# A change to a kernel

A Trainium2 kernel in raw Bass. Each change is traced through the code before it is run; then its result is given, and at the end why.

## The inputs

From the reference program:

~~~python
kernel_name = 'mk_seq_preln_d4_jaxref_r8_d91d40'
~~~

The reference program's inputs, by name, type and shape:

~~~text
L0_attn_x: float32 [4, 512, 128]
L0_attn_w_qkv: float32 [384, 128]
L0_attn_w_o: float32 [128, 128]
L0_ffn_q_node_w: float32 [15, 128]
L0_ffn_q_node_b: float32 [15]
L0_ffn_q_w1: float32 [16, 128, 64]
L0_ffn_q_b1: float32 [16, 64]
L0_ffn_q_w2: float32 [16, 64, 128]
L0_ffn_q_b2: float32 [16, 128]
L0_ffn_k_node_w: float32 [15, 128]
L0_ffn_k_node_b: float32 [15]
L0_ffn_k_w1: float32 [16, 128, 64]
L0_ffn_k_b1: float32 [16, 64]
L0_ffn_k_w2: float32 [16, 64, 128]
L0_ffn_k_b2: float32 [16, 128]
L0_ffn_v_node_w: float32 [15, 128]
L0_ffn_v_node_b: float32 [15]
L0_ffn_v_w1: float32 [16, 128, 64]
L0_ffn_v_b1: float32 [16, 64]
L0_ffn_v_w2: float32 [16, 64, 128]
L0_ffn_v_b2: float32 [16, 128]
L1_attn_Wq: float32 [128, 128]
L1_attn_Wk: float32 [128, 128]
L1_attn_Wv: float32 [128, 128]
L1_attn_Wout: float32 [128, 128]
L1_attn_bout: float32 [128]
L1_ffn_router_w: float32 [128, 16]
L1_ffn_router_b: float32 [16]
L1_ffn_w_gate: float32 [16, 128, 176]
L1_ffn_w_up: float32 [16, 128, 176]
L1_ffn_w_down: float32 [16, 176, 128]
L1_ffn_sw_gate: float32 [128, 176]
L1_ffn_sw_up: float32 [128, 176]
L1_ffn_sw_down: float32 [176, 128]
L2_attn_in_proj_w: float32 [256, 128]
L2_attn_conv_w: float32 [128, 1, 4]
L2_attn_conv_b: float32 [128]
L2_attn_x_proj_w: float32 [33, 128]
L2_attn_dt_proj_w: float32 [128, 1]
L2_attn_dt_proj_b: float32 [128]
L2_attn_A_log: float32 [128, 16]
L2_attn_out_proj_w: float32 [128, 128]
L2_ffn_Wg: float32 [128, 8]
L2_ffn_W1: float32 [8, 128, 256]
L2_ffn_W2: float32 [8, 128, 256]
L2_ffn_W3: float32 [8, 256, 128]
L3_attn_W_in: float32 [128, 128]
L3_attn_b_in: float32 [128]
L3_attn_W_gx: float32 [128, 128]
L3_attn_b_gx: float32 [128]
L3_attn_W_ga: float32 [128, 128]
L3_attn_b_ga: float32 [128]
L3_attn_a_param: float32 [128]
L3_attn_W_out: float32 [128, 128]
L3_attn_b_out: float32 [128]
L3_ffn_weight: float32 [8, 128, 128]
L3_ffn_bias: float32 [8, 128]
L3_ffn_router_weight: float32 [8, 128]
L3_ffn_router_bias: float32 [8]
~~~

## The kernel

This version passes the check below. Parts that the changes do not touch are left out, as marked.

~~~python
from contextlib import ExitStack
import numpy as np
import concourse.bass as bass
from concourse import mybir
F32 = mybir.dt.float32
BF16 = mybir.dt.bfloat16
U32 = mybir.dt.uint32
ALU = mybir.AluOpType
ACT = mybir.ActivationFunctionType
AX = mybir.AxisListType
P = 128
D = 128
NB, S = 4, 512
TT = S // P
NT = NB * TT
NTOK = NB * S
# ... lines 17 to 28 left out
E1, F1, K1 = 16, 176, 2
F1R = F1 - P
CAP = int(np.ceil(1.25 * NTOK * K1 / E1))
NPAIR = E1 // 2
PT = 2 * CAP // P
# ... lines 34 to 39 left out
def shape_constants():
    bf = mybir.dt.np(BF16)
    eye = np.eye(P, dtype=np.float32)
# ... lines 43 to 48 left out
        for step in range(DEPTH):
# ... lines 50 to 61 left out
        for row in range(P):
# ... lines 63 to 69 left out
    before = np.triu(np.ones((P, P), np.float32), 1)
# ... lines 71 to 77 left out
def build(nc, a, out):
    with ExitStack() as ctx:
        held = {}
        ctx.enter_context(nc.allow_non_contiguous_dma(reason="a bias goes one element to a partition"))
        def sb(name, shape, dt=F32):
            return ctx.enter_context(nc.sbuf_tensor("sb_" + name, shape, dt))
        def sem(name):
            if name not in held:
                held[name] = ctx.enter_context(nc.semaphore(name))
            return held[name]
        psum = ctx.enter_context(nc.psum_tensor("psum", [P, 8, S], F32))
        x = sb("x", [P, NB, S])
        h = sb("h", [P, NB, S])
        eye, center, mean, ones = (sb(n, [P, P]) for n in ("eye", "center", "mean", "ones"))
        sumspread, before, iota = sb("sumspread", [P, P]), sb("before", [P, P], BF16), sb("iota", [P, 16])
        row_of = sb("row_of", [P, K1, NT])
        row_at = sb("row_at", [P, 2, PT], U32)
        ones_b = sb("ones_b", [P, P], BF16)
        eye_b = sb("eye_b", [P, P], BF16)
# ... lines 97 to 102 left out
        wT = sb("wT", [P, 12, D])
# ... lines 104 to 111 left out
        b2 = sb("b2", [P, 3, D])
        node_b = sb("node_b", [P, 1])
        woT = sb("woT", [P, GROUPS, D])
        bout1 = sb("bout1", [P, 1])
        router1, router1_row = sb("router1", [P, E1]), sb("router1_row", [P, E1])
        shared_gate_up = sb("shared_gate_up", [P, 2 * P])
# ... lines 118 to 124 stand in the diff
        wconv = sb("wconv", [P, DCONV, D])
        conv_diag = sb("conv_diag", [P, DCONV, P])
        ygate = sb("ygate", [P, S])
# ... lines 128 to 133 left out
        w_3 = sb("w_3", [P, 4, D])
# ... lines 135 to 137 left out
        w_e3 = sb("w_e3", [P, E3, D])
        bias3 = sb("bias3", [P, D])
# ... lines 140 to 144 left out
        def view(at, n, dt=F32):
            return scr[:, at:at + n] if dt is F32 else scr[:, at:at + n].bitcast(dt)
# ... lines 147 to 149 left out
        wraw = view(4096, 12 * D).rearrange("p (n d) -> p n d", n=12)
        rows = view(8192, NB * TT * D).rearrange("p (t d) -> p t d", d=D)
# ... lines 152 to 178 left out
        def by_expert(at):
            return view(at, NT * E1).rearrange("p (t e) -> p t e", t=NT)
# ... lines 181 to 187 left out
        def wide_by_expert(n, tiles, dt=F32, width=E1):
            at = 2 * NT * ROW + n
            size = tiles * width if dt is not BF16 else tiles * width // 2
            block = WIDE[:, at:at + size]
            return (block if dt is F32 else block.bitcast(dt)).rearrange("p (t e) -> p t e", t=tiles)
        def wide_by_choice(n, dt=F32):
            at = 2 * NT * ROW + 1664 + n * K1 * NT
            block = WIDE[:, at:at + K1 * NT]
            return (block if dt is F32 else block.bitcast(dt)).rearrange("p (k t) -> p k t", k=K1)
# ... lines 197 to 208 left out
        def tiles_of(part):
            return slice(part[0] * TT, (part[-1] + 1) * TT)
        gathered = view(6208, 2 * NT * D).rearrange("p (t k d) -> p t k d", t=NT, k=K1)
# ... lines 212 to 221 stand in the diff
        def batches(at):
            return view(at, NB * S).rearrange("p (b s) -> p b s", b=NB)
# ... lines 224 to 229 left out
        spare_q, spare_k = (t[:].rearrange("p h s -> p (h s)").bitcast(F32) for t in (qstack, kstack))
# ... lines 231 to 234 left out
        stacked_parts = [kstack[:].rearrange("p h s -> p (h s)")[:, (10 + n) * S:(11 + n) * S] for n in range(PARTS)]
# ... lines 236 to 251 left out
        expert_in = nc.dram_tensor("expert_in", [E1 * CAP, ROW], F32, kind="Internal").ap()
        expert_out = nc.dram_tensor("expert_out", [K1 * NTOK, D], F32, kind="Internal").ap()
        x_ready, ln_done = sem("x_ready"), sem("ln_done")
        LOADED2 = 16 * (4 + PARTS * (NB - 1))
        GTILES = 4 * TT
# ... lines 257 to 263 stand in the diff
        spread2_loaded = [(group, NB * (STACKS if group in stacked else 16 * PARTS)) for group in stacked + max_stacked]
        pick_rows3 = nc.dram_tensor("pick_rows3", [NB, E3, S], BF16, kind="Internal").ap()
# ... lines 266 to 279 left out
        PARTS3 = ((0, 1), (2,), (3,))
        OUT_BANKS = (7, 7, 7, 6)
# ... lines 282 to 308 stand in the diff
            sp.dma_start(eye[:], a["c_eye"]).then_inc(sem("input_loaded"), 16)
            xr = a["L0_attn_x"].rearrange("b (t p) d -> p (b t) d", p=P)
# ... lines 311 to 314 left out
            square = {WV0: a["L0_attn_w_qkv"][2 * D:3 * D, :], WO0: a["L0_attn_w_o"], WQ1: a["L1_attn_Wq"], WK1: a["L1_attn_Wk"],
                      WV1: a["L1_attn_Wv"], WO1: a["L1_attn_Wout"], WX2: a["L2_attn_in_proj_w"][0:D, :],
                      WZ2: a["L2_attn_in_proj_w"][D:2 * D, :], WOUT2: a["L2_attn_out_proj_w"], WSSM: a["L2_attn_x_proj_w"],
# ... lines 318 to 320 left out
            for f, name in enumerate(TREES):
# ... lines 322 to 327 left out
            for f, name in enumerate(TREES):
# ... lines 329 to 331 left out
            for half, group in enumerate(("trees_loaded", "trees_rest")):
                ls, cs = (slice(half * n // 2, (half + 1) * n // 2) for n in (LEAVES, HCH))
                for f, name in enumerate(TREES):
                    load(group, w1[f].rearrange("p (l h) -> p l h", h=LEAF_W)[:, ls, :],
                         a[f"L0_ffn_{name}_w1"].rearrange("l d h -> d l h")[:, ls, :])
                for f, name in enumerate(TREES):
                    load(group, w2[f][:, cs, :], a[f"L0_ffn_{name}_w2"].rearrange("(c t) h o -> (t h) c o", t=2)[:, cs, :])
            for f, name in enumerate(TREES):
                load("trees_rest", b2[32 * f:32 * f + LEAVES, f, :], a[f"L0_ffn_{name}_b2"])
            load("attn1_loaded", sumspread[:], a["c_sumspread"])
            sp.wait_ge(sem("cleared"), N_CLEARED)
# ... lines 343 to 356 left out
            for n in range(4):
                sp.dma_start(result[n], blank[:, 0:8 * D]).then_inc(sem("result_cleared"), 16)
# ... lines 359 to 372 left out
            for n in range(4):
                sp.dma_start(table[n], blank).then_inc(sem("table_cleared"), 16)
# ... lines 375 to 385 left out
            def stack(b, g):
                hs = slice(4 * g, 4 * g + 4)
                for j in range(PARTS):
                    rows_j = slice(PARTS * DH * j, PARTS * DH * (j + 1))
                    sp.dma_start(qstack[rows_j, hs, :], q_bounce[hs].rearrange("h i d s -> (i d) h s")).then_inc(stacked[g], 16)
                    for i in range(PARTS):
                        r = DH * (PARTS * j + i)
                        sp.dma_start(kstack[r:r + DH, hs, :], k_bounce[hs, j].rearrange("h d s -> d h s")).then_inc(stacked[g], 16)
            def stack_maxima(b, g):
                n = GROUPS * b + g
                sp.wait_ge(sem("max_rows_ready"), n + 1)
                for i in range(PARTS):
                    sp.dma_start(qstack[96 + i:97 + i, 4 * g:4 * g + 4, :],
                                 max_rows[4 * i:4 * i + 4, g % 2, :]).then_inc(max_stacked[g], 16)
            def stack_batch(b, first, last):
                for g in range(GROUPS):
                    n = GROUPS * b + g
                    if g == 0 or not last:
# ... lines 404 to 406 left out
                    if g < GROUPS - 1 or not last:
                        stack_maxima(*((b, g + 1) if g < GROUPS - 1 else (b + 1, 0)))
                    if g == 0 and not last:
                        bounce(b + 1)
            pair_in = expert_in.rearrange("(q t p) d -> q p t d", q=NPAIR, t=PT)
            choice_rows = expert_out.rearrange("(k t p) d -> p t k d", k=K1, p=P)
# ... lines 413 to 424 stand in the diff
                load_down(q)
            bounce(0)
# ... lines 427 to 430 left out
            with sp.Fori(1, NB - 1) as b:
                stack_batch(b, False, False)
            stack_batch(NB - 1, False, True)
            sp.wait_ge(sem("scattered"), 16 * K1 * NT)
            for q in range(2):
# ... lines 436 to 447 stand in the diff
            for b in range(NB):
                for k in range(K1):
                    ts = slice(b * TT, (b + 1) * TT)
# ... lines 451 to 456 left out
            for b in range(1, NB):
                rows_of = slice(BATCH_ROWS * b, BATCH_ROWS * (b + 1))
                for n, part in enumerate(stacked_parts):
                    sp.dma_start(wparts[BATCH_ROWS * n:BATCH_ROWS * (n + 1), b, :], part[rows_of, :]).then_inc(sem("ffn2_loaded"), 16)
            for n in range(NB * E2):
                b, e = divmod(n, E2)
# ... lines 463 to 469 left out
            for b in range(NB):
# ... lines 471 to 475 left out
                for k in range(2):
                    es = slice(k * E3 // 2, (k + 1) * E3 // 2)
# ... lines 478 to 482 left out
                sp.dma_start(orr[:, b * TT:(b + 1) * TT, :], rows[:, b * TT:(b + 1) * TT, :]).then_inc(sem("stored"), 16)
            sp.wait_ge(sem("stored"), 16 * NB)
# ... lines 485 to 491 stand in the diff
            for n, (t, value) in enumerate(clears):
                if n >= 1:
                    pool.wait_ge(sem("cleared"), n)
                pool.memset(t, value).then_inc(sem("cleared"), 1)
            pool.wait_ge(sem("cleared"), N_CLEARED - 1)
            pool.memset(v32[:, :, :, DH], 1.0).then_inc(sem("cleared"), 1)
            pool.wait_ge(sem("result_cleared"), 64)
            pool.memset(blank_rows[:, :, D], SKIP).then_inc(sem("blank_marked"), 1)
            pool.wait_ge(setup, SETUP.index("row_numbers") + 1)
            pool.wait_ge(sem("table_cleared"), 64)
            pool.wait_ge(sem("exp1"), NB * GROUPS * GTILES - GTILES // 2)
            for p, part in enumerate(PARTS1):
                for b in part:
                    ts = slice(b * TT, (b + 1) * TT)
                    pool.wait_ge(sem("h_rows_ready"), b + 1)
                    nc.gpsimd.tensor_copy(h_rows[1][:, ts, 0:D], h_rows[0][:, ts, 0:D]).then_inc(sem("rows_doubled"), 1)
# ... lines 508 to 510 left out
                pool.wait_ge(setup, SETUP.index(f"places1_{p}") + 1)
                for t in range(NT)[tiles_of(part)]:
                    for k in range(K1):
                        nc.gpsimd.indirect_dma_start(
                            out=expert_in, out_offset=bass.IndirectOffsetOnAxis(ap=scatter_at[:, k, t:t + 1], axis=0),
                            in_=h_rows[k][:, t, :], in_offset=None, bounds_check=E1 * CAP - 1,
                            oob_is_err=False).then_inc(sem("scattered"), 16)
            nc.gpsimd.tensor_tensor(x[:, NB - 1, :], x[:, NB - 1, :], h[:, NB - 1, :], ALU.add).then_inc(sem("h_added"), 1)
# ... lines 519 to 525 stand in the diff
                        oob_is_err=False).then_inc(y_stored[q % 2], 16)
            def drive_states(b, begin):
                for n in range(NSTATE):
                    pool.wait_ge(sem("b_spread"), b * NSTATE + n + 1)
                    if n >= RB or not begin:
# ... lines 531 to 542 left out
        def _(pe):
            def bank(n, m=S):
                return psum[:, n, 0:m]
            def mm(out_, w, r, start=True, stop=True, **kw):
                return nc.tensor.matmul(out_, w, r, start=start, stop=stop, **kw)
# ... lines 548 to 617 left out
            def up(b, c):
# ... lines 619 to 628 left out
                for f in range(3):
                    rr = slice(32 * f, 32 * f + 32)
                    mm(bank(f), offpath[rr, c, :], gates[rr, b % 2, :], False, True, tile_position=(32 * f, 0)).then_inc(sem("hidden0"), 1)
            def down(b, c):
                for f in range(3):
                    pe.wait_ge(*hid_done(b, 3 * c + f))
                    if c == 0 and b >= 1:
                        pe.wait_ge(sem("qkv0_ready"), 3 * (b - 1) + f + 1)
                    acts = hidden[:, c % 2, f, :]
                    if f < 2:
                        m = mm(bank(3 + f), w2[f][:, c, :], acts, c == 0, False)
                    else:
                        for t in range(TT):
                            m = mm(psum[:, 5, t * D:(t + 1) * D], acts[:, t * P:(t + 1) * P], w2[f][:, c, :],
                                   c == 0 and t == 0, False, skip_group_check=True)
                    if c < HCH - 1:
                        continue
                    if f == 0:
                        pe.wait_ge(sem("path_ready"), 2 * b + 2)
                    if f < 2:
                        m = mm(bank(3 + f), b2[:, f, :], leaf, False, True)
                    else:
                        for t in range(TT):
                            m = mm(psum[:, 5, t * D:(t + 1) * D], leaf[:, t * P:(t + 1) * P], b2[:, f, :],
                                   False, t == TT - 1, skip_group_check=True)
                    m.then_inc(sem("tree_out"), 1)
# ... lines 655 to 725 left out
            def score_for_max(b, g, i, first):
# ... lines 727 to 732 left out
                mm(bank(MAX_BANKS[i % 4]), qstack[0:96, 4 * g + j, t * P:(t + 1) * P], kstack[0:96, 4 * g + j, :]).then_inc(sem("scores1"), 1)
# ... lines 734 to 740 left out
            def score(b, g, i, first):
# ... lines 742 to 747 left out
                mm(bank(2 + i % 2), kstack[:, 4 * g + j, kt * P:(kt + 1) * P], qstack[:, 4 * g + j, :]).then_inc(sem("scoresT1"), 1)
# ... lines 749 to 784 left out
            def count1(p, at):
                ts = tiles_of(PARTS1[p])
                n = ts.stop - ts.start
                pe.wait_ge(setup, SETUP.index(f"chosen1_{p}") + 1)
# ... lines 789 to 795 left out
            def attend_batch(b, first, last):
                def route_beside(g, kt):
# ... lines 798 to 816 left out
                    elif (g, kt) == (3, 0):
                        pe.wait_ge(setup, SETUP.index("places1_0") + 1)
                        score1(1, 0)
                        turn_h(2, 4)
                def beside(g, kt):
# ... lines 822 to 836 left out
                    elif (g, kt) == (0, 3) and not first:
                        pe.wait_ge(*((setup, SETUP.index("logits1_0") + 1) if last else (sem("kparts_ready"), b + 2)))
# ... lines 839 to 853 left out
                    elif (g, kt) == (2, 1):
                        pe.wait_ge(*((sem("h_rows_ready"), 2) if last else (sem("vtok_ready"), b + 2)))
# ... lines 856 to 868 left out
                    elif (g, kt) == (3, 1):
                        pe.wait_ge(*((sem("sums_logged"), n - 1) if last else (sem("max_rows_ready"), n + 2)))
# ... lines 871 to 876 left out
                for g in range(GROUPS):
                    begin = first and g == 0
# ... lines 879 to 893 left out
            pe.wait_ge(setup, SETUP.index("eye_b") + 1)
# ... lines 895 to 942 left out
            def shared_up_hi(b):
                mm(psum[0:HI + F1R, SHARED_BANKS[b % 2][2], :], shared_hi[:], h[:, b, :]).then_inc(sem("shared_up"), 1)
            def shared_out(b):
# ... lines 946 to 948 left out
                mm(bank(7), shared_down[:, 0, :], shared_hid[b % 2][0], True, False)
                mm(bank(7), shared_down[:, 1, :], shared_hid[b % 2][1], False, True).then_inc(sem("shared_out"), 1)
            pe.wait_ge(setup, SETUP.index("chosen1_1") + 1)
# ... lines 952 to 959 left out
            pe.wait_ge(setup, SETUP.index("places1_1") + 1)
            score1(2, 1)
            turn_h(NB - 1, 7)
            pe.wait_ge(setup, SETUP.index("logits1_2") + 1)
# ... lines 964 to 972 left out
            def score_tokens(w, n, at, row=None):
                if row is not None:
                    mm(psum[:, at, 0:NT * n].rearrange("p (t e) -> p t e", t=NT), ones[:],
                       row[:].unsqueeze(1).broadcast_to([P, NT, n]), True, False, skip_group_check=True)
                for t in range(NT):
# ... lines 978 to 1021 stand in the diff
            N2LN = NB * ATTN2
            def turn_back(b):
# ... lines 1024 to 1026 left out
                for t in range(TT):
                    m = nc.tensor.transpose(psum[:, 6 + b % 2, t * P:(t + 1) * P], gathered[:, b * TT + t, 0, :], eye[:])
# ... lines 1029 to 1042 left out
            def convolve(b, begin=0, end=DCONV):
                pe.wait_ge(ln_done, N2LN + b + 1)
                for back in range(begin, end):
# ... lines 1046 to 1065 left out
            pe.wait_ge(setup, SETUP.index("wconv") + 1)
# ... lines 1067 to 1106 left out
            def add_state(i):
                pe.wait_ge(sem("read_ready"), i + 1)
                mm(bank(6), eye[:], read[:, i % 2, :], i % NSTATE == 0, i % NSTATE == NSTATE - 1).then_inc(sem("y_added"), 1)
# ... lines 1110 to 1313 left out
        def _(act):
            def bank(n, m=S):
                return psum[:, n, 0:m]
            def f(out_, in_, func, **kw):
                return nc.scalar.activation(out_, in_, func, **kw)
# ... lines 1319 to 1347 left out
            for k in range(3):
                act.wait_ge(sem("w_turned"), k + 1)
                f(wT[:, 4 * k:4 * k + 4, :], bank(4 + k).rearrange("p (n d) -> p n d", n=4), ACT.Copy).then_inc(sem("wT_ready"), 1)
            layer_norm(ATTN0)
            act.wait_ge(sem("attn0_mm"), 1)
            f(value_sum[:], psum[:, 0, 0:NB], ACT.Copy).then_inc(sem("attn0_out"), 1)
            act.wait_ge(sem("attn0_mm"), 2)
            f(attn0[:], psum[:, 1, 0:NB], ACT.Copy).then_inc(sem("attn0_out"), 1)
# ... lines 1356 to 1358 left out
            def copy_vT(b, at=6):
                act.wait_ge(sem("qkv1_done"), 3 * b + 3)
                f(vT1, bank(at), ACT.Copy).then_inc(sem("vT_ready"), 1)
# ... lines 1362 to 1365 left out
            def copy_trees(b):
                for t, dst in enumerate((qT0, kT0, v0)):
                    act.wait_ge(sem("tree_out"), 3 * b + t + 1)
                    f(dst, bank(3 + t), ACT.Copy).then_inc(sem("qkv0_ready"), 1)
# ... lines 1370 to 1375 left out
            def copy_turned(b, t, at):
                act.wait_ge(sem("probs_turned0"), b * TT + t + 1)
                f(probsT0[:, :, t * P:(t + 1) * P], bank(at).rearrange("p (k q) -> p k q", k=TT),
                  ACT.Copy).then_inc(sem("probsT0"), 1)
# ... lines 1380 to 1411 left out
            def copy_max_rows(b, g):
# ... lines 1413 to 1416 left out
                f(max_rows[0:4 * PARTS, g % 2, :], psum[0:4 * PARTS, 6, :], ACT.Copy).then_inc(sem("max_rows_ready"), 1)
            def copy_heads(b, g):
# ... lines 1419 to 1422 left out
                f(head_raw, bank(HEADS_BANK), ACT.Copy).then_inc(sem("head_raw_ready"), 1)
# ... lines 1424 to 1431 left out
            def exp_router(p):
                ts = tiles_of(PARTS1[p])
                act.wait_ge(setup, SETUP.index(f"logits1_{p}") + 1)
                f(prob_r[:, ts, :], prob_r[:, ts, :], ACT.Exp).then_inc(sem("act_setup"), 1)
            def copy_h_rows(b, at):
                act.wait_ge(sem("h_turned"), b + 1)
                f(h_rows[0][:, b * TT:(b + 1) * TT, 0:D], bank(at).rearrange("p (t d) -> p t d", t=TT), ACT.Copy).then_inc(sem("h_rows_ready"), 1)
            def route_beside(g, kt):
                if (g, kt) == (0, 2):
                    exp_router(0)
                if (g, kt) == (1, 2):
                    act.wait_ge(setup, SETUP.index("row_numbers") + 1)
# ... lines 1444 to 1454 left out
            def exp_batch(b, first, last):
                for g in range(GROUPS):
                    n = GROUPS * b + g
                    begin = first and g == 0
                    for kt in range(TT):
                        for j in range(4):
                            i = 4 * kt + j
                            act.wait_ge(sem("scoresT1"), n * GTILES + i + 1)
                            if j == 0 and (kt >= 2 or not begin):
                                act.wait_ge(sem("keys_added"), n * TT + kt - 1)
                            f(expT[:, kt % 2, j, :], bank(2 + i % 2), ACT.Exp).then_inc(sem("exp1"), 1)
                        if kt == 0 and not begin:
                            copy_heads(*((b, g - 1) if g >= 1 else (b - 1, GROUPS - 1)))
                        if kt == (1 if g == 2 else 0) and (g < GROUPS - 1 or not last):
                            copy_max_rows(*((b, g + 1) if g < GROUPS - 1 else (b + 1, 0)))
                        if kt == 2 and g == 1 and not last:
                            copy_vT(b + 1)
                        if kt == (3, 1, 2, 1)[g] and not begin:
                            invert_sums(*((b, g - 1) if g >= 1 else (b - 1, GROUPS - 1)))
                        if last:
                            route_beside(g, kt)
                        if (g, kt) == (3, 2) and not first and not last:
                            center_and_square_one(FFN1, b - 1, MISC_BANK)
                        if (g, kt) == (3, 3) and not first and not last:
# ... lines 1479 to 1487 left out
            def shared_gates(b):
# ... lines 1489 to 1491 left out
                lo, _, hi = ((0, 4, 5), (2, 3, 1))[b % 2]
                f(shared_act0, bank(lo), ACT.Silu).then_inc(sem("shared_gate"), 1)
                f(shared_act1[HI:HI + F1R], psum[0:F1R, hi, :], ACT.Silu).then_inc(sem("shared_gate"), 1)
            shared_gates(0)
            nc.scalar.preload_act_table_set(LOG_EXP)
            exp_router(2)
# ... lines 1498 to 1520 stand in the diff
            act.wait_ge(setup, SETUP.index("a_neg") + 1)
            def conv_silu(b):
                act.wait_ge(sem("conv_ready"), b + 1)
                f(xconv[:, b, :], bank((4, 5, 0, 1)[b]), ACT.Silu, bias=conv_b[:]).then_inc(sem("xconv_ready"), 1)
            def gate_silu(b):
                act.wait_ge(sem("z_done"), b + 1)
                f(zgate[:, b, :], bank(2 + b % 2), ACT.Silu).then_inc(sem("zgate_ready"), 1)
# ... lines 1528 to 1548 left out
            for b in range(NB):
                conv_silu(b)
                gate_silu(b)
                if b == NB - 2:
                    take_step_size(0)
                    f(bc_raw, psum[0:2 * NSTATE, 7, :], ACT.Copy).then_inc(sem("dtv_ready"), 1)
# ... lines 1555 to 1569 left out
            def take_b(i):
# ... lines 1571 to 1573 left out
                f(bcast_b[:, i % RB, :], bank(i % 2), ACT.Copy).then_inc(sem("b_spread"), 1)
# ... lines 1575 to 1599 left out
            def copy_weights2(b):
                act.wait_ge(sem("weights_turned2"), b + 1)
                f(turned2[0:E2, b, :], psum[0:E2, 6, :], ACT.Copy).then_inc(sem("turned2_ready"), 1)
            def silu2(n):
# ... lines 1604 to 1606 left out
                f(gact2[:, n % UP2, :], bank(2 * (n % UP2)), ACT.Silu).then_inc(sem("gact2_ready"), 1)
# ... lines 1608 to 1625 left out
            def decays3(b):
                if b == 0:
                    act.wait_ge(setup, SETUP.index("apar_8") + 1)
# ... lines 1629 to 1642 left out
            def copy_rows4(b, at):
                act.wait_ge(sem("rows3_turned"), b + 1)
                f(chosen_rows[0:E3, b, :], psum[0:E3, at, :], ACT.Copy).then_inc(sem("rows3_ready"), 1)
            def copy_out(b):
                act.wait_ge(sem("x_turned"), NB + b + 1)
                f(rows[:, b * TT:(b + 1) * TT, :], bank((3, 5, 1, 2)[b]).rearrange("p (t d) -> p t d", t=TT),
                  ACT.Copy).then_inc(sem("out_rows"), 1)
# ... lines 1650 to 1672 left out
            act.wait_ge(setup, SETUP.index("half_b") + 1)
# ... lines 1674 to 1685 left out
            act.wait_ge(setup, SETUP.index("gap2") + 1)
# ... lines 1687 to 1725 left out
        def _(dve):
            v = nc.vector
            def bank(n, m=S):
                return psum[:, n, 0:m]
            class Steps:
                def __init__(self, name, b, per, before=0):
                    self.sem, self.b, self.per, self.n, self.before = sem(name), b, per, 0, before
# ... lines 1733 to 1735 left out
                def wait(self):
                    dve.wait_ge(self.sem, self.b * self.per + (self.before + self.n))
# ... lines 1738 to 1806 left out
            def place_values(b, g):
# ... lines 1808 to 1811 left out
                v.tensor_copy(v32[:, :, hs, 0:DH], vtok[:, :, hs, :]).then_inc(sem("v_ready"), 1)
            v.tensor_copy(eye_b[:], eye[:]).then_inc(setup, 1)
# ... lines 1814 to 1911 left out
            class Routing1:
                def __init__(self, p, at, counts_at):
                    self.p, self.at, self.counts_at, self.ts = p, at, counts_at, tiles_of(PARTS1[p])
                    self.nt = self.ts.stop - self.ts.start
                    steps = [21 + 2 * TT * len(part) for part in PARTS1]
                    self.st = Steps("q_step", 0, steps[p], Q_STEPS + sum(steps[:p]))
                def subtract_peak(self):
# ... lines 1919 to 1923 left out
                    v.tensor_tensor(prob_r[:, ts, :], scores, each(peak_r[:, ts], E1), ALU.subtract).then_inc(setup, 1)
                def choose(self):
# ... lines 1926 to 1933 left out
                    v.tensor_tensor(chosen1[:, ts, :], first_r[:, ts, :], second_r[:, ts, :], ALU.add).then_inc(setup, 1)
# ... lines 1935 to 1943 left out
                def place(self):
# ... lines 1945 to 1958 left out
                    v.tensor_copy(scatter_at[:, :, ts], scatter_f[:, :, ts]).then_inc(setup, 1)
            routings = [Routing1(p, at, counts_at) for p, (at, counts_at) in enumerate(((MISC_BANK, 0), (0, 1), (1, 6)))]
            def number_rows():
# ... lines 1962 to 1964 left out
                m.then_inc(setup, 1)
# ... lines 1966 to 1984 left out
            def maxima_batch(b, first, last):
                for g in range(GROUPS):
                    ahead = (b, g + 2) if g < 2 else (b + 1, g - 2)
                    for kt in range(TT):
# ... lines 1989 to 2001 left out
                        if (g, kt) == (2, 0) and not last:
# ... lines 2003 to 2005 left out
                        if last:
# ... lines 2007 to 2011 left out
                        if (g, kt) == (3, 0):
                            if not first and not last:
                                add_attention(b - 1, MISC_BANK)
                            if not last:
                                place_values(b + 1, 2)
                        if kt == 3 and (g < 2 or not last):
                            cut_maxima(*ahead)
            dve.wait_ge(sem("cleared"), N_CLEARED)
# ... lines 2020 to 2039 left out
            for b in range(NB):
                maxima_batch(b, b == 0, b == NB - 1)
            divide_heads(NB - 1, GROUPS - 1)
# ... lines 2043 to 2049 stand in the diff
                for n, (src, gates_, dst, rr) in enumerate(((up, shared_act0, shared_hid[b % 2][0], slice(0, P)),
                                                            (hi, shared_act1, shared_hid[b % 2][1], slice(HI, HI + F1R)))):
                    dve.wait_ge(sem("shared_gate"), 2 * b + n + 1)
# ... lines 2053 to 2055 left out
                    m = v.tensor_tensor(dst[rr], psum[rr, src, :], gates_[rr], ALU.mult)
# ... lines 2057 to 2064 left out
            routings[2].weigh()
            routings[2].place()
            for b in range(1, NB):
# ... lines 2068 to 2093 stand in the diff
                    m = v.tensor_scalar(gathered[:, t, 0, :], gathered[:, t, 0, :], pair_weight1[:, 0, t:t + 1], None, ALU.mult)
                m.then_inc(sem("max_step"), 1)
                dve.wait_ge(sem("max_step"), NB * GROUPS * PARTS + b + 1)
# ... lines 2097 to 2104 left out
            v.tensor_scalar(dt_rep[:], ones[:], wT[:, WSSM, 2 * NSTATE:2 * NSTATE + 1], None, ALU.mult).then_inc(setup, 1)
            dve.wait_ge(sem("act_setup"), 4)
            v.tensor_scalar(a_neg[:], a_neg[:], -1.0, None, ALU.mult).then_inc(setup, 1)
            for k in range(DCONV):
                m = v.tensor_scalar(conv_diag[:, k, :], eye[:], conv_w[:, k:k + 1], None, ALU.mult)
# ... lines 2110 to 2113 left out
            m.then_inc(setup, 1)
            dve.wait_ge(sem("attn3_loaded"), 16 * 9)
            v.tensor_scalar(half_b[:], b_3[:, W_GX:W_GA + 1], 0.5, None, ALU.mult).then_inc(setup, 1)
            dve.wait_ge(sem("conv_spread"), 1)
            v.tensor_tensor(wconv[:], bank(0).rearrange("p (k d) -> p k d", k=DCONV),
                            wT[:, WX2, :].unsqueeze(1).broadcast_to([P, DCONV, D]), ALU.mult).then_inc(setup, 1)
# ... lines 2120 to 2235 left out
            v.tensor_tensor(peak1, top1[:, :, 1], top1[:, :, 0], ALU.subtract).then_inc(setup, 1)
# ... lines 2237 to 2254 left out
            v.scalar_tensor_tensor(a_par[:, 1:2], a_par[:, 0:1], 0.0, a_par[:, 1:2], ALU.max, ALU.add).then_inc(setup, 1)
            dve.wait_ge(setup, SETUP.index("apar") + 1)
            v.tensor_scalar(a_par[:, 2:3], a_par[:, 1:2], -4.0, None, ALU.mult)
            v.tensor_scalar(a_par[:, 3:4], a_par[:, 1:2], -8.0, None, ALU.mult).then_inc(setup, 1)
# ... lines 2259 to 2276 left out
            def route4(p, at):
                part = PARTS3[p]
                t0, nt = part[0] * TT, len(part) * TT
                steps = [2 * len(q) * TT + 3 for q in PARTS3]
# ... lines 2281 to 2332 left out
            for b in range(NB):
                for e in range(E3):
# ... lines 2335 to 2338 left out
                    if n >= RP:
                        dve.wait_ge(sem("y3_added"), n - RP + 1)
# ... lines 2341 to 2347 stand in the diff
    from concourse.bass_utils import run_bass_kernel_spmd
    nc = bacc.Bacc("TRN2", target_bir_lowering=False, num_devices=1)
    arrays = {name: np.ascontiguousarray(value) for name, value in {**inputs, **shape_constants()}.items()}
    args = {name: nc.dram_tensor(name, value.shape, mybir.dt.from_np(value.dtype), kind="ExternalInput").ap()
            for name, value in arrays.items()}
    out = nc.dram_tensor("out", (NTOK, D), F32, kind="ExternalOutput").ap()
    build(nc, args, out)
    result = run_bass_kernel_spmd(nc, [arrays], core_ids=[0])
    return result.results[0]["out"].reshape(NB, S, D)
~~~

## The check

Each version is built for the chip and then run in the instruction-level simulator with its race detector on. The run must end, and the outputs must be finite and agree with the reference within bounds. A version can fail by a data race, a semaphore race, a deadlock, NaN or inf, wrong values, a read of memory that it has not written, or a refusal by the build. The simulator fills memory that was never written with NaN and refuses most reads of bytes that still belong to an earlier tile. The race detector takes semaphore waits and drains, with what follows from them, as order. Queue order serves between TensorE's matmuls and transposes, except in the row-tile case below; on another engine it does not order a compute instruction's write after an earlier compute instruction's read, whatever the distance. It also counts as data races, when nothing orders them, two engines on one PSUM bank and 32-partition quadrant, reads included; two matmuls from different row tiles of one tiling mode into one bank and quadrant; and two Pool instructions in which different Q7 cores both read or both write the same 16 partitions, the cores being counted from each operand's start partition. A wait on an engine's compute instruction covers its earlier compute instructions. Most reads of SBUF or PSUM bytes last written under another tensor's name are refused, padding included.

## Change 1, to the kernel above

~~~diff
--- before.py
+++ after.py
@@ -118,7 +118,7 @@
         HI = 64
         shared_hi = sb("shared_hi", [P, HI + F1R])
         shared_down = sb("shared_down", [P, 2, D])
-        gate_up, down_ = sb("gate_up", [P, 2, 2, 2 * F1]), sb("down", [P, 2, 2, 2, D])
+        gate_up, down_ = sb("gate_up", [P, 2, 2, P + HI + F1R + P]), sb("down", [P, 2, 2, 2, D])
         v32 = sb("v32", [P, TT, HEADS, 32])
         qstack = sb("qstack", [P, HEADS, S], BF16)
         kstack = sb("kstack", [P, HEADS, S], BF16)
@@ -212,10 +212,10 @@
         shared_act0, shared_act1 = (view(8272 + S * n, S) for n in range(2))
         shared_hid = ((view(9296, S), view(9808, S)), (view(14336, S), view(14848, S)))
         x_in = view(10320, 2 * PT * ROW).rearrange("p (r t d) -> p r t d", r=2, t=PT)
-        xT_in = view(11616, 2 * P).rearrange("p (r t) -> p r t", r=2)
-        gate_act = view(11872, 2 * F1).rearrange("p (r f) -> p r f", r=2)
-        hid_rows = view(12224, 4 * P).rearrange("p (r f) -> p r f", r=2)
-        hidT = view(0, 4 * P).rearrange("p (r f t) -> p r f t", r=2, f=2)
+        UP_LOW = P + HI + F1R
+        xT_in = view(1792, 2 * PT * P).rearrange("p (r t) -> p r t", r=2)
+        gate_low, gate_high = (view(3072 + 2 * CAP * n, 2 * CAP).rearrange("p (e t) -> p e t", e=2) for n in range(2))
+        hid_low, hid_high = (view(4352 + 2 * CAP * n, 2 * CAP).rearrange("p (e t) -> p e t", e=2) for n in range(2))
         y_rows = view(512, 2 * PT * D).rearrange("p (r t d) -> p r t d", r=2, t=PT)
         blank = view(10240, 10 * ROW)
         blank_rows = blank.rearrange("p (r d) -> p r d", r=10)
@@ -257,7 +257,7 @@
         GPAIRS = GTILES // 2
         STACKS, BOUNCES = 16 * PARTS * (1 + PARTS), 16 * 2 * PARTS
         stacked, max_stacked = ([sem(f"{n}{g}") for g in range(GROUPS)] for n in ("stacked", "max_stacked"))
-        PAIR_LOADS = 16 * 5
+        PAIR_LOADS = 16 * 6
         gathered_sem, x_loaded, y_stored = ([sem(f"{n}{g}") for g in range(m)] for n, m in
                                             (("gathered", NB), ("x_loaded", 2), ("y_stored", 2)))
         weight_rows2 = nc.dram_tensor("weight_rows2", [NB, E2, S], F32, kind="Internal").ap()
@@ -282,27 +282,12 @@
         def outs_before(stage):
             return NB * (FFN0, FFN1, ATTN2, ATTN3).index(stage)
         setup = sem("setup")
-        SETUP = ("eye_b", "row_numbers", "logits1_0", "chosen1_0", "places1_0", "logits1_1", "chosen1_1", "places1_1", "hid1",
+        SETUP = ("eye_b", "row_numbers", "logits1_0", "chosen1_0", "places1_0", "logits1_1", "chosen1_1", "places1_1",
                  "logits1_2", "chosen1_2", "places1_2", "dt_rep", "a_neg", "conv_diag", "half_b", "wconv", "gap2", "apar", "apar_8")
-        def run_tiles(engine, steps):
-            per = 2 * PT
-            def turn_of(u, begin):
-                for c in range(per):
-                    for k, step in enumerate(steps):
-                        if step is None:
-                            continue
-                        if c >= k:
-                            step(u, c - k, per * u + c - k, begin)
-                        elif not begin:
-                            step(u - 1, per + c - k, per * (u - 1) + per + c - k, False)
-            turn_of(0, True)
-            with engine.Fori(1, E1 // 4) as u:
-                turn_of(u, False)
-            last = E1 // 4 - 1
-            for c in range(len(steps) - 1):
-                for k, step in enumerate(steps):
-                    if step is not None and k > c:
-                        step(last, per + c - k, per * last + per + c - k, False)
+        NSTEP = 2 * NPAIR
+        UP_RING = 4
+        def up_bank(s, i):
+            return 4 + (3 * s + i) % UP_RING
         block = ctx.enter_context(nc.Block())
         @block.sync
         def _(sp):
@@ -413,12 +398,12 @@
             def load_tokens(q):
                 sp.dma_start(x_in[:, q % 2], pair_in[q]).then_inc(x_loaded[q % 2], 16)
             def load_gate_up(q):
-                for at, n in ((0, "gate"), (F1, "up")):
-                    sp.dma_start(gate_up[:, q % 2, :, at:at + F1],
-                                 a[f"L1_ffn_w_{n}"][2 * q:2 * q + 2].rearrange("e d f -> d e f")).then_inc(x_loaded[q % 2], 16)
+                for at, n, lo, hi in ((0, "gate", 0, F1), (P + HI, "up", P, F1), (UP_LOW, "up", 0, P)):
+                    sp.dma_start(gate_up[:, q % 2, :, at:at + hi - lo],
+                                 a[f"L1_ffn_w_{n}"][2 * q:2 * q + 2, :, lo:hi].rearrange("e d f -> d e f")).then_inc(x_loaded[q % 2], 16)
             def load_down(q):
                 for k, (lo, hi) in enumerate(((0, P), (P, F1))):
-                    sp.dma_start(down_[0:hi - lo, q % 2, :, k, :],
+                    sp.dma_start(down_[HI * k:HI * k + hi - lo, q % 2, :, k, :],
                                  a["L1_ffn_w_down"][2 * q:2 * q + 2].rearrange("e f d -> f e d")[lo:hi]).then_inc(x_loaded[q % 2], 16)
             for q in range(2):
                 load_gate_up(q)
@@ -436,12 +421,13 @@
                 load_tokens(q)
             for q in range(2, NPAIR + 2):
                 if q < NPAIR:
-                    sp.wait_ge(sem("xT1_ready"), PT * (q - 1))
+                    sp.wait_ge(sem("xT1_ready"), 2 * (q - 1))
+                    sp.wait_ge(sem("rows_known"), q - 1)
                     load_tokens(q)
-                    sp.wait_ge(sem("hid1_ready"), PT * (q - 1))
+                    sp.wait_ge(sem("hid1_ready"), 4 * (q - 1))
                     load_gate_up(q)
                 if q < NPAIR:
-                    sp.wait_ge(sem("y1_ready"), PT * (q - 1))
+                    sp.wait_ge(sem("y1_done"), 2 * (q - 1))
                     load_down(q)
             for r in range(2):
                 sp.wait_ge(y_stored[r], 16 * PT * (NPAIR // 2))
@@ -485,7 +471,7 @@
         @block.gpsimd
         def _(pool):
             clears = [(wraw, 0.0), (b2[:], 0.0), (node_b[:], 0.0), (eps[:], EPS), (one[:], 1.0), (woT[:], 0.0),
-                      (blank, 0.0), (shared_down[:], 0.0), (down_[:], 0.0), (v32[:], 0.0), (qstack[64:P, :, :], 0.0), (kstack[64:96, :, :], 0.0),
+                      (blank, 0.0), (shared_down[:], 0.0), (down_[:], 0.0), (gate_up[:, :, :, F1:P + HI], 0.0), (v32[:], 0.0), (qstack[64:P, :, :], 0.0), (kstack[64:96, :, :], 0.0),
                       (kstack[96:P, :, :], 1.0), (wparts[:], 0.0), (ones_b[:], 1.0), (bias3[:], 0.0), (router1_row[:], 0.0),
                       (router3_row[:], 0.0), (shared_hi[:], 0.0)]
             assert len(clears) == N_CLEARED - 1
@@ -519,7 +505,7 @@
             for q in range(NPAIR):
                 pool.wait_ge(sem("rows_known"), q + 1)
                 for j in range(PT):
-                    pool.wait_ge(sem("y1_ready"), PT * q + j + 1)
+                    pool.wait_ge(sem("y1_ready"), 2 * q + 1 + j // 2)
                     nc.gpsimd.indirect_dma_start(
                         out=expert_out, out_offset=bass.IndirectOffsetOnAxis(ap=row_at[:, q % 2, j:j + 1], axis=0),
                         in_=y_rows[:, q % 2, j, :], in_offset=None, bounds_check=K1 * NTOK - 1,
@@ -978,44 +964,49 @@
                     m = mm(psum[:, at, t * n:(t + 1) * n], h[:, t // TT, t % TT * P:(t % TT + 1) * P], w,
                            t == 0 and row is None, t == NT - 1, skip_group_check=True)
                 m.then_inc(sem("route_scored"), 1)
-            def tile(c):
-                p, j = divmod(c, PT)
-                if j == PT // 2:
-                    return ((slice(0, P // 2), p, 0), (slice(P // 2, P), p, 1))
-                return ((slice(0, P), p, j // (PT // 2 + 1)),)
-            def turn_in(u, c, n, begin):
-                r = c // PT
-                if c % PT == 0:
-                    pe.wait_ge(x_loaded[r], PAIR_LOADS * (u + 1))
-                if c >= 2 or not begin:
-                    pe.wait_ge(sem("xT1_ready"), n - 1)
-                nc.tensor.transpose(psum[:, c % 2, 0:P], x_in[:, r, c % PT, 0:D], eye[:]).then_inc(sem("x1_turned"), 1)
-            def gate_and_up(u, c, n, begin):
-                pe.wait_ge(sem("xT1_ready"), n + 1)
-                if c >= 2 or not begin:
-                    pe.wait_ge(sem("hid1_ready"), n - 1)
-                for rows_, p, e in tile(c):
-                    m = mm(psum[rows_, 2 + c % 2, 0:2 * F1], xT_in[:, c % 2, rows_], gate_up[:, p, e, :],
-                           tile_position=(0, rows_.start))
-                m.then_inc(sem("up1_done"), 1)
-            def turn_hidden(u, c, n, begin):
-                pe.wait_ge(sem("hid1_ready"), n + 1)
-                if c >= 2 or not begin:
-                    pe.wait_ge(sem("hidT1_ready"), n - 1)
-                for k in range(2):
-                    m = nc.tensor.transpose(psum[:, 4 + c % 2, k * P:(k + 1) * P], hid_rows[:, c % 2, k * P:(k + 1) * P], eye[:])
-                m.then_inc(sem("hid1_turned"), 1)
-            def down(u, c, n, begin):
-                pe.wait_ge(sem("hidT1_ready"), n + 1)
-                if c >= 2 or not begin:
-                    pe.wait_ge(sem("y1_ready"), n - 1)
-                for rows_, p, e in tile(c):
-                    for k in range(2):
-                        m = mm(psum[rows_, 6 + c % 2, 0:D], hidT[:, c % 2, k, rows_], down_[:, p, e, k, :], k == 0, k == 1,
-                               tile_position=(0, rows_.start))
+            def turn_in(s):
+                q, e = divmod(s, 2)
+                if e == 0:
+                    pe.wait_ge(x_loaded[q % 2], PAIR_LOADS * (q // 2 + 1))
+                if s >= 2:
+                    pe.wait_ge(sem("xT1_ready"), s - 1)
+                for i, t in enumerate(((0, 1, 2), (3, 4))[e]):
+                    m = nc.tensor.transpose(psum[:, e, i * P:(i + 1) * P], x_in[:, q % 2, t, 0:D], eye[:])
+                m.then_inc(sem("x1_turned"), 1)
+            def gate_and_up(s):
+                q, e = divmod(s, 2)
+                tokens = xT_in[:, q % 2, e * CAP:(e + 1) * CAP]
+                weights = gate_up[:, q % 2, e, :]
+                pe.wait_ge(sem("xT1_ready"), s + 1)
+                if s >= 2:
+                    pe.wait_ge(sem("hid1_ready"), 2 * (s - 1))
+                mm(bank(up_bank(s, 0), CAP), weights[:, 0:P], tokens).then_inc(sem("up1_done"), 1)
+                if s >= 1:
+                    pe.wait_ge(sem("gate1_ready"), 2 * s - 1)
+                mm(bank(up_bank(s, 1), CAP), weights[:, UP_LOW:UP_LOW + P], tokens).then_inc(sem("up1_done"), 1)
+                if s >= 1:
+                    pe.wait_ge(sem("hid1_ready"), 2 * s - 1)
+                mm(psum[0:UP_LOW - P, up_bank(s, 2), 0:CAP], weights[:, P:UP_LOW], tokens).then_inc(sem("up1_done"), 1)
+            def down(s):
+                q, e = divmod(s, 2)
+                pe.wait_ge(sem("hid1_ready"), 2 * s + 2)
+                if q >= 1:
+                    pe.wait_ge(sem("y1_ready"), 2 * (q - 1) + e + 1)
+                for at, col, row, n in (((0, 0, 0, P), (P, P, 0, P), (2 * P, 2 * P, 0, HI)) if e == 0 else
+                                        ((0, 0, HI, HI), (HI, P, 0, P), (HI + P, 2 * P, 0, P))):
+                    for k, hid in enumerate((hid_low, hid_high)):
+                        m = mm(psum[row:row + n, 2 + e, col:col + D], hid[:, e, at:at + n], down_[:, q % 2, e, k, :],
+                               k == 0, k == 1, tile_position=(0, row))
                 m.then_inc(sem("y1_done"), 1)
             pe.wait_ge(sem("shared_added"), NB)
-            run_tiles(pe, (turn_in, gate_and_up, turn_hidden, down))
+            turn_in(0)
+            for s in range(NSTEP + 1):
+                if s + 1 < NSTEP:
+                    turn_in(s + 1)
+                if s < NSTEP:
+                    gate_and_up(s)
+                if s >= 1:
+                    down(s - 1)
             pe.wait_ge(sem("ffn1_loaded"), 16 * N_FFN1)
             pe.wait_ge(setup, SETUP.index("conv_diag") + 1)
             mm(bank(0), ones[:], conv_diag[:].rearrange("p k d -> p (k d)")).then_inc(sem("conv_spread"), 1)
@@ -1498,23 +1489,26 @@
             copy_h_rows(NB - 1, 7)
             for b in range(1, NB):
                 shared_gates(b)
-            def copy_in(u, c, n, begin):
-                act.wait_ge(sem("x1_turned"), n + 1)
-                if c >= 2 or not begin:
-                    act.wait_ge(sem("up1_done"), n - 1)
-                f(xT_in[:, c % 2, :], psum[:, c % 2, 0:P], ACT.Copy).then_inc(sem("xT1_ready"), 1)
-            def gate(u, c, n, begin):
-                act.wait_ge(sem("up1_done"), n + 1)
-                if c >= 2 or not begin:
-                    act.wait_ge(sem("hid1_ready"), n - 1)
-                f(gate_act[:, c % 2, :], psum[:, 2 + c % 2, 0:F1], ACT.Silu).then_inc(sem("gate1_ready"), 1)
-            def copy_out(u, c, n, begin):
-                r = c // PT
-                act.wait_ge(sem("y1_done"), n + 1)
-                if c % PT == 0 and not begin:
-                    act.wait_ge(y_stored[r], 16 * PT * u)
-                f(y_rows[:, r, c % PT, :], psum[:, 6 + c % 2, 0:D], ACT.Copy).then_inc(sem("y1_ready"), 1)
-            run_tiles(act, (copy_in, gate, None, copy_out))
+            def copy_in(s):
+                q, e = divmod(s, 2)
+                act.wait_ge(sem("x1_turned"), s + 1)
+                if q >= 2:
+                    act.wait_ge(sem("up1_done"), 6 * (q - 1))
+                at, n = ((0, 3 * P), (3 * P, 2 * P))[e]
+                f(xT_in[:, q % 2, at:at + n], bank(e, n), ACT.Copy).then_inc(sem("xT1_ready"), 1)
+            def gate(s):
+                e = s % 2
+                act.wait_ge(sem("up1_done"), 3 * s + 1)
+                if s >= 2:
+                    act.wait_ge(sem("hid1_ready"), 2 * (s - 1))
+                f(gate_low[:, e, :], bank(up_bank(s, 0), CAP), ACT.Silu).then_inc(sem("gate1_ready"), 1)
+                act.wait_ge(sem("up1_done"), 3 * s + 3)
+                f(gate_high[HI:HI + F1R, e, :], psum[0:F1R, up_bank(s, 2), 0:CAP], ACT.Silu).then_inc(sem("gate1_ready"), 1)
+            copy_in(0)
+            for s in range(NSTEP):
+                if s + 1 < NSTEP:
+                    copy_in(s + 1)
+                gate(s)
             act.wait_ge(sem("attn2_loaded"), 80)
             nc.scalar.preload_act_table_set(LOG_EXP)
             f(a_neg[:], a_neg[:], ACT.Exp).then_inc(sem("act_setup"), 1)
@@ -2043,7 +2037,6 @@
             add_attention(NB - 1, MISC_BANK)
             for _, hi in shared_hid:
                 v.memset(hi, 0.0)
-            v.memset(hid_rows, 0.0).then_inc(setup, 1)
             normalize_one(FFN1, NB - 1)
             def shared_products(b):
                 _, up, hi = ((0, 4, 5), (2, 3, 1))[b % 2]
@@ -2068,26 +2061,41 @@
                 shared_products(b)
                 add_shared(b - 1)
             add_shared(NB - 1)
-            def find_rows(u, c, begin):
-                r = c // PT
-                dve.wait_ge(x_loaded[r], PAIR_LOADS * (u + 1))
-                if not begin:
-                    dve.wait_ge(y_stored[r], 16 * PT * u)
-                v.tensor_copy(row_at[:, r, :], x_in[:, r, :, D]).then_inc(sem("rows_known"), 1)
-            def hidden_rows(u, c, n, begin):
-                if c % PT == 0:
-                    find_rows(u, c, begin)
-                dve.wait_ge(sem("gate1_ready"), n + 1)
-                if c >= 2 or not begin:
-                    dve.wait_ge(sem("hid1_turned"), n - 1)
-                v.tensor_tensor(hid_rows[:, c % 2, 0:F1], psum[:, 2 + c % 2, F1:2 * F1], gate_act[:, c % 2, :],
-                                ALU.mult).then_inc(sem("hid1_ready"), 1)
-            def copy_hidden(u, c, n, begin):
-                dve.wait_ge(sem("hid1_turned"), n + 1)
-                if c >= 2 or not begin:
-                    dve.wait_ge(sem("y1_done"), n - 1)
-                v.tensor_copy(hidT[:, c % 2], psum[:, 4 + c % 2, 0:2 * P].rearrange("p (f t) -> p f t", f=2)).then_inc(sem("hidT1_ready"), 1)
-            run_tiles(dve, (None, hidden_rows, copy_hidden, None))
+            for e in range(2):
+                v.memset(hid_high[:, e, :], 0.0)
+            def find_rows(q):
+                dve.wait_ge(x_loaded[q % 2], PAIR_LOADS * (q // 2 + 1))
+                if q >= 2:
+                    dve.wait_ge(y_stored[q % 2], 16 * PT * (q // 2))
+                v.tensor_copy(row_at[:, q % 2, :], x_in[:, q % 2, :, D]).then_inc(sem("rows_known"), 1)
+            def expert_hidden(s):
+                e = s % 2
+                if s >= 2:
+                    dve.wait_ge(sem("y1_done"), s - 1)
+                dve.wait_ge(sem("up1_done"), 3 * s + 2)
+                dve.wait_ge(sem("gate1_ready"), 2 * s + 1)
+                v.tensor_tensor(hid_low[:, e, :], bank(up_bank(s, 1), CAP), gate_low[:, e, :], ALU.mult).then_inc(sem("hid1_ready"), 1)
+                dve.wait_ge(sem("up1_done"), 3 * s + 3)
+                dve.wait_ge(sem("gate1_ready"), 2 * s + 2)
+                rr = slice(HI, HI + F1R)
+                v.tensor_tensor(hid_high[rr, e, :], psum[rr, up_bank(s, 2), 0:CAP], gate_high[rr, e, :], ALU.mult).then_inc(sem("hid1_ready"), 1)
+            def copy_out(s):
+                q, e = divmod(s, 2)
+                dve.wait_ge(sem("y1_done"), s + 1)
+                if e == 0:
+                    v.tensor_copy(y_rows[0:HI, q % 2, 2, :], psum[0:HI, 2, 2 * P:3 * P])
+                    v.tensor_copy(y_rows[:, q % 2, 0:2, :], bank(2, 2 * P).rearrange("p (t d) -> p t d", t=2)).then_inc(sem("y1_ready"), 1)
+                else:
+                    v.tensor_copy(y_rows[HI:P, q % 2, 2, :], psum[HI:P, 3, 0:P])
+                    v.tensor_copy(y_rows[:, q % 2, 3:5, :],
+                                  psum[:, 3, P:3 * P].rearrange("p (t d) -> p t d", t=2)).then_inc(sem("y1_ready"), 1)
+            for s in range(NSTEP + 1):
+                if s < NSTEP and s % 2 == 0:
+                    find_rows(s // 2)
+                if s < NSTEP:
+                    expert_hidden(s)
+                if s >= 1:
+                    copy_out(s - 1)
             def combine(b):
                 dve.wait_ge(gathered_sem[b], 16 * K1)
                 for t in range(b * TT, (b + 1) * TT):
@@ -2341,7 +2349,7 @@
                     v.tensor_tensor(picked[:, e % RP, :], h[:, b, :], picks3[:, b % 2, e, :], ALU.mult).then_inc(sem("picked_ready"), 1)
                     beside_picks(b, e)
             add_batch3(NB - 1)
-N_CLEARED = 20
+N_CLEARED = 21
 N_FFN1 = 4 + 2 + 4 + 2
 def kernel(**inputs):
     import concourse.bacc as bacc
~~~

### Trace

1. Hunks in order.
- gate_up: last dim 2·F1=352 becomes 128+64+48+128=368.
- Scratch views: xT_in, gate_low/high and hid_low/high at words 1792 to 5632; hid_rows and hidT dropped.
- PAIR_LOADS: 80 to 96.
- SETUP loses "hid1"; run_tiles is replaced by NSTEP and the ring up_bank over banks 4 to 7.
- Loads: gate_up takes three DMAs; down's high part goes to partitions 64:112.
- sync: new waits on xT1_ready, rows_known, hid1_ready, y1_done.
- Pool: one more clear; the store wait on y1_ready is reworded.
- TensorE: turn_in (banks 0,1), gate_and_up (banks 4 to 7), down (banks 2,3).
- ScalarE: copy_in, gate. VectorE: hid_high memset, find_rows, expert_hidden, copy_out. N_CLEARED: 21.

2. Constants. CAP = ceil(1.25·2048·2/16) = 320, NPAIR = 8, PT = 640//128 = 5, NSTEP = 16, UP_LOW = 240. The views run xT_in 1792–3072, gate_low to 3712, gate_high to 4352, hid_low to 4992, hid_high to 5632. y_rows covers 512–1792, so these do not overlap. Who else uses 1792–5632 at this time is partly in left-out lines. gate_up grows by 64 words a partition, which is small.

3. Clears. The list has 20 entries, and `assert len(clears) == N_CLEARED - 1` gives 21−1 = 20. The pad `gate_up[:, :, :, F1:P + HI]` is columns 176:192. The loads fill 0:176, 192:240 and 240:368, so every column is written. The stationary slice P:UP_LOW has 112 columns: gate high on output rows 0:48, zeros on 48:64, up high on 64:112. That matches `psum[0:F1R, ...]` and `rr = slice(HI, HI + F1R)`.

4. Is there an uninitialised row in the high contraction? `v.memset(hid_high[:, e, :], 0.0)` covers all 128 partitions of both slots, and the products then rewrite only 64:112. down_ is cleared and its rows 64:112 loaded. Zero meets zero elsewhere. TensorE waits hid1_ready, a later VectorE instruction, so the memsets are covered.

5. Load counts. Each pair adds 1 token, 3 gate/up and 2 down DMAs = 6·16 = 96 = PAIR_LOADS. Slot reuse at q=2: xT1_ready ≥ 2 (turns of steps 0,1 read x_in), rows_known ≥ 1, hid1_ready ≥ 4 (all pair 0 up matmuls), y1_done ≥ 2 (both downs). Each covers its overwritten buffer. Could it cycle? turn_in(4) is issued in trip s=3 and needs down(1), issued in trip 2. turn_in(6), in trip 5, needs down(3), issued in trip 4. No cycle there.

6. PSUM ring. up_bank gives s=0: 4,5,6; s=1: 7,4,5; s=2: 6,7,4; s=3: 5,6,7.
- s=1 i=1 on bank 4 waits gate1_ready ≥ 1, after ScalarE read it; i=2 on bank 5 waits hid1_ready ≥ 1, after VectorE read it.
- s=2 i=0 on bank 6 waits hid1_ready ≥ 2, after both readers; i=1 on bank 7 waits gate1_ready ≥ 3.
- The pattern continues. In the shared third bank ScalarE reads quadrants 0,1 and VectorE 2,3, and VectorE waits gate1_ready besides. No collision.
- Banks 0,1: turn_in(s) waits xT1_ready ≥ s−1, which is copy_in(s−2). Banks 2,3: down(s) waits y1_ready ≥ s−1, which is copy_out(s−2). Before step 0, shared_added ≥ NB holds.

7. down. Step e=0 puts tokens 0:128, 128:256, 256:320 at columns 0, 128, 256, the last on rows 0:64. Step e=1 puts its first 64 tokens on rows 64:128, column 0. Each group is start then stop with nothing between, so first_mm clearing the bank's bits, as the Trainium skill's PSUM page states, hits only finished groups. Row tile is always 0. copy_out reads the same columns. Rows 64:128 of token tile 2 therefore come from the odd step.

8. SBUF reuse. xT_in: copy_in for q≥2 waits up1_done ≥ 6(q−1), which is both steps of pair q−2. gate_low and gate_high: hid1_ready ≥ 2(s−1) covers step s−2. hid: y1_done ≥ s−1 covers down(s−2). y_rows and row_at: find_rows(q) waits y_stored before copy_out of that pair. All ordered.

9. Pool store wait: `pool.wait_ge(sem("y1_ready"), 2 * q + 1 + j // 2)`. y1_ready is raised once in each branch of `copy_out(s)`, on the last copy only, so s = 0..15 gives 16 in all. ScalarE's old copy_out, which raised it 40 times (the old largest wait was 5·7+4+1 = 40), is removed.
For q=0: j=0,1 wait 1 (step 0); j=2,3 wait 2 (step 1); j=4 waits 1+2 = 3, which is step 2 of the next pair. Is this merely late? copy_out(2) occurs in VectorE trip 3, before find_rows(2) in trip 4, which needs y_stored[0] ≥ 80. So pair 0 gets through.
Middle q=3: j=4 waits 9, given by copy_out(8) in trip 9, before find_rows(5) in trip 10 asks for pair 3's stores. It also gets through.
Last q=7: j=0,1 wait 15, j=2,3 wait 16, j=4 waits 14+1+2 = 17. The loop `for s in range(NSTEP + 1)` ends with copy_out(15), leaving y1_ready at 16. Nothing printed raises it again, and the old count of 40 leaves no room for a hidden increment.

10. Consequence. GpSimd stays at that wait, and its later instructions never start. y_stored[1] receives 4·80−16 = 304, while sync executes `sp.wait_ge(y_stored[r], 16 * PT * (NPAIR // 2))`, 320, for r=1. Sync therefore stops before the gathers, combine never gets gathered_sem, and the run cannot end.

11. Remaining place: conv_spread rewrites bank 0 after the loop. gate_and_up(14) and (15) waited xT1_ready ≥ 15 and 16, so the last reads of banks 0 and 1 are past.

12. Weighing. The printed orderings of banks and buffers close, and no certain earlier race or bad read was found. What remains possible is a clash of the new views with scratch users in left-out lines. The wait for 17 on a semaphore that reaches 16 is certain on every schedule. The forecast is a hang in the last pair's store.

Verdict before the run: it deadlocks (chance of passing: 3 in 100).

### Result

The version failed with a data race.

~~~text
RaceCondition: Single-core race (core 0)
WRITE(sb_scr) without proper synchronization with prior op WRITE(sb_scr) which is DVE instruction #538, but this WRITE is only synchronized with DVE instructions through #537.
Prior Instruction I-8119 : DVE Memset out=[dt.float32@sb_scr_set+4992:[[15360, 128], [1, 320]]] mode=Const constant=0 
Current Instruction I-8128 : DVE TensorTensor wait:S[gate1_ready]>=2 out=[dt.float32@sb_scr_set+988032:[[15360, 48], [1, 320]]] in=[dt.float32@psum_set+265216:[[4096, 48], [1, 320]], dt.float32@sb_scr_set+986752:[[15360, 48], [1, 320]]] op=AluOpType.mult  update:S[hid1_ready]++1
~~~

## Trying a fix

The message names two VectorE writes to `scr`. The prior one, instruction #538, is `v.memset(hid_high[:, e, :], 0.0)` at e=0: word 4352+640 = 4992, 128 partitions, 320 words. The current one is the second product of `expert_hidden(0)`: 988032 = 64·15360+4992, 48 partitions, inside the cleared slot. Its waits, on up1_done and gate1_ready, reach VectorE only through #537, and queue order does not order the writes. The change brought in the unsignalled memsets; slot 1 has the same slip at s=1. The repair needs an increment on the last memset and one VectorE wait before the loop, covering both slots. Separately, `2 * q + 1 + j // 2` asks at q=7, j=4 for 17, while `copy_out` raises y1_ready only 16 times; tiles 2 to 4 need 2q+2.

~~~diff
--- before.py
+++ after.py
@@ -506,5 +506,5 @@
                 pool.wait_ge(sem("rows_known"), q + 1)
                 for j in range(PT):
-                    pool.wait_ge(sem("y1_ready"), 2 * q + 1 + j // 2)
+                    pool.wait_ge(sem("y1_ready"), 2 * q + 1 + min(j // 2, 1))
                     nc.gpsimd.indirect_dma_start(
                         out=expert_out, out_offset=bass.IndirectOffsetOnAxis(ap=row_at[:, q % 2, j:j + 1], axis=0),
@@ -2063,5 +2063,7 @@
             add_shared(NB - 1)
             for e in range(2):
-                v.memset(hid_high[:, e, :], 0.0)
+                m = v.memset(hid_high[:, e, :], 0.0)
+            m.then_inc(sem("hid_high_cleared"), 1)
+            dve.wait_ge(sem("hid_high_cleared"), 1)
             def find_rows(q):
                 dve.wait_ge(x_loaded[q % 2], PAIR_LOADS * (q // 2 + 1))
~~~

The wait follows both memsets and precedes every product, so both slots are ordered. The Pool wait now peaks at 16, so y_stored[1] can reach 320 and sync can go on to the gathers. The patch adds one semaphore while the change dropped hid1_turned and hidT1_ready. The printed bank and buffer orders close on recount; the remaining risk is a clash of the moved scratch views with left-out users after the expert loop. Chance of passing: 76 in 100.

The patched version passed the check.

The run confirms that the two hunks together suffice for the check; it was not run on a chip, and neither hunk was tested alone, so the count of 17 stands by arithmetic. The patch orders the overwrite and keeps the change. The words "slot 1 has the same slip at s=1" above are false. The product there waits for up1_done ≥ 6, and the sixth up matmul itself waits for hid1_ready ≥ 1, which is raised by a VectorE instruction after both memsets; slot 1 was already ordered. Only slot 0 needed a new order, so the single wait before the whole loop, on the second memset, is wider than needed.

## Why change 1 failed

The deciding rule comes from the check: between two VectorE writes to the same bytes, order is a semaphore wait or a drain, with what follows from them, not queue position. The matmul and Silu waits before the product follow from other instructions, none of which waits on the memset.

Before the change, the padded buffer's clear carried an increment, `v.memset(hid_rows, 0.0).then_inc(setup, 1)`, at position "hid1". ScalarE's wait in `exp_router(2)` for "logits1_2", which stands after "hid1" in `SETUP`, counted that increment before the first `gate`, and the product waited for gate1_ready. The change dropped the increment and put the new clear after `add_shared(NB - 1)`, where no such wait counts it before slot 0's product.

The second fault's rule is a count: a wait above the last value that a semaphore reaches never ends.

On a chip the case is unclear. The Trainium skill's VectorE page says a next instruction does not start until the pipeline empties unless it is not held, and measures stale reads after writes; it does not settle this write after write, with several instructions between.

The trace in hindsight. Step 4 went wrong. It quoted the memset and said "the products then rewrite only 64:112", then checked only the TensorE reader: "TensorE waits hid1_ready, a later VectorE instruction, so the memsets are covered." Write after write inside VectorE was never examined. The sentence on the TensorE reader is true, since by the check a wait on an engine's compute instruction covers its earlier compute instructions; it says nothing of the product.

Step 8's "All ordered" looked at reuse across steps and never at the first write. Step 12's "no certain earlier race" falls with it, so the verdict named the wrong kind of failure.

Step 9's count holds: the last pair's j=4 waits for 17 and y1_ready ends at 16. That hang was not seen in a run, because the race at s=0 stops the run first. The patched version removes it with `2 * q + 1 + min(j // 2, 1)`, at most 16.

To carry over. When a change adds a VectorE clear of bytes that later VectorE instructions rewrite, look for an order from the clear to each first rewrite: a drain, or a wait that follows, directly or through another engine, from the clear or from a later VectorE compute instruction. Covering the other engine's reader is not enough.
